# A change to a kernel

A Trainium2 kernel in Tile. Each change is traced through the code before it is run; then its result is given, and at the end why.

## The inputs

From the reference program:

~~~python
kernel_name = 'mk_xattn_ffn_d2_seqx_r4_7c2863'
~~~

The reference program's inputs, by name, type and shape:

~~~text
x: float32 [8, 256, 256]
ctx_768: float32 [8, 256, 192]
mask_BxS2_bf1: bool [8, 256]
L0_xattn_Wq: float32 [256, 256]
L0_xattn_Wk: float32 [192, 256]
L0_xattn_Wv: float32 [192, 256]
L0_xattn_Wo: float32 [256, 256]
L0_ffn_norm_gamma: float32 [256]
L0_ffn_slot_norm_gamma: float32 [256]
L0_ffn_slot_embeds: float32 [8, 128, 256]
L0_ffn_w1: float32 [8, 256, 1024]
L0_ffn_b1: float32 [8, 1024]
L0_ffn_w2: float32 [8, 1024, 256]
L0_ffn_b2: float32 [8, 256]
L1_xattn_w_q: float32 [256, 1024]
L1_xattn_w_k: float32 [192, 1024]
L1_xattn_w_v: float32 [192, 1024]
L1_xattn_w_out: float32 [1024, 256]
L1_xattn_b_out: float32 [256]
L1_ffn_W_r: float32 [256, 256]
L1_ffn_W_k: float32 [256, 256]
L1_ffn_W_v: float32 [256, 256]
L1_ffn_mu_r: float32 [256]
L1_ffn_mu_k: float32 [256]
~~~

## The kernel

This version passes the check below. Parts that the changes do not touch are left out, as marked.

~~~python
from contextlib import ExitStack
import concourse.bass as bass
import concourse.tile as tile
from concourse import mybir
from concourse.masks import make_identity
from concourse._compat import with_exitstack
F32 = mybir.dt.float32
U8 = mybir.dt.uint8
AF = mybir.ActivationFunctionType
ALU = mybir.AluOpType
AX = mybir.AxisListType
P = 128
B, S, D, C = 8, 256, 256, 192
NT = B * S // P
H = 16
HD0, HD1 = 16, 64
DA = H * HD1
E, SL, HID = 8, 128, 1024
BIG = float(2.0**100)
EPS = 1e-5
def run_grouped(steps, background, pieces, order, size=2):
    background = list(background)
    groups = [steps[i : i + size] for i in range(0, len(steps), size)]
    depth = max(len(s) for s in steps)
    for n in range(len(groups) + depth - 1):
        for k in order:
            if k is None:
                for piece in background[:pieces]:
                    piece()
                background = background[pieces:]
            elif 0 <= n - k < len(groups):
                for step in groups[n - k]:
                    if k < len(step) and step[k] is not None:
                        step[k]()
    for piece in background:
        piece()
def run_pipeline(steps, background=(), per_tick=1):
    background = list(background)
    depth = max(len(s) for s in steps)
    for n in range(len(steps) + depth - 1):
        for k in range(depth):
            i = n - k
            if 0 <= i < len(steps) and k < len(steps[i]) and steps[i][k] is not None:
                steps[i][k]()
        for _ in range(per_tick):
            if background:
                background.pop(0)()
    for piece in background:
        piece()
@with_exitstack
def kernel_body(ctx: ExitStack, tc: tile.TileContext, a: dict, out: bass.AP):
    nc = tc.nc
# ... lines 53 to 59 stand in the diff
        tc.keep_in_program_order(nc.tensor.transpose(out, in_, ident))
# ... lines 61 to 71 stand in the diff
    ident = const.tile([P, P], F32, name="ident")
    gam = const.tile([P, 2], F32, name="gam")
    sgam = const.tile([P, 2], F32, name="sgam")
    b1 = const.tile([P, E, HID // P], F32, name="b1")
    anyk = const.tile([P, B], F32, name="anyk")
    epsb = const.tile([P, 1], F32, name="epsb")
    make_identity(nc, ident)
    nc.gpsimd.memset(epsb, EPS)
    def load_x(p):
        nc.sync.dma_start(
            x_sb[:, 4 * p : 4 * p + 4, :],
            a["x"][512 * p : 512 * (p + 1), :].rearrange("(t p) d -> p t d", p=P),
        )
    def ln_half(half, name):
        mv = stat.tile([P, 8, 2], F32, tag="mv", name=f"mv_{name}")
        for i in range(8):
            st = stat.tile([P, 6], F32, tag="bst", bufs=4, name=f"bst_{name}_{i}")
            nc.vector.bn_stats(st, x_sb[:, half * 8 + i, :])
            nc.vector.bn_aggr(mv[:, i, :], st)
        rstd = stat.tile([P, 8], F32, tag="rstd", name=f"rstd_{name}")
        nc.scalar.activation(rstd, mv[:, :, 1], AF.Sqrt, bias=epsb)
        nc.vector.reciprocal(rstd, rstd)
        return mv, rstd
    def ln_pair(p, name):
        mv = stat.tile([P, 4, 2], F32, tag="mvp", bufs=4, name=f"mvp_{name}")
        for i in range(4):
            st = stat.tile([P, 6], F32, tag="bst", bufs=4, name=f"bst_{name}_{i}")
            nc.vector.bn_stats(st, x_sb[:, 4 * p + i, :])
            nc.vector.bn_aggr(mv[:, i, :], st)
        rstd = stat.tile([P, 4], F32, tag="rstdp", bufs=4, name=f"rstdp_{name}")
        nc.scalar.activation(rstd, mv[:, :, 1], AF.Sqrt, bias=epsb)
        nc.vector.reciprocal(rstd, rstd)
        return mv, rstd
    def normed(b, mv, scl, name, of=8):
        xh = work.tile([P, 2, D], F32, tag="xh", bufs=3, name=f"xh_{name}_{b}")
        for t in range(2):
            i = (2 * b + t) % of
            nc.vector.tensor_scalar(
                xh[:, t, :],
                x_sb[:, 2 * b + t, :],
                mv[:, i, 0:1],
                scl[:, i : i + 1],
                ALU.subtract,
                ALU.mult,
            )
        return xh
    def transposed(xh, name, turn=None):
        pt = ps_mm(f"pt_{name}")
        for c in range(2):
            for t in range(2):
                (turn or free_transpose)(
                    pt[:, c * 256 + t * P : c * 256 + (t + 1) * P],
                    xh[:, t, c * P : (c + 1) * P])
        return pt.rearrange("p (c n) -> p c n", c=2)
    moe_stats = {}
    moe_pool = ExitStack()
    snT = moe_pool.enter_context(tc.tile_pool(name="snp", bufs=1)).tile(
        [P, 2, E * SL], F32, name="snT"
    )
# ... lines 131 to 142 stand in the diff
        maskb = w0.tile([P, B * S], U8, name="maskb")
        nc.scalar.dma_start(maskb, a["mask"].partition_broadcast(P))
        wq = w0.tile([P, 2, 512], F32, name="wq")
        nc.scalar.dma_start(wq, a["wq0"].rearrange("(c p) f -> p c f", p=P))
        cq = w0.tile([P, 1], F32, name="cq")
        nc.scalar.dma_start(cq, a["cq"])
# ... lines 149 to 166 stand in the diff
        nc.vector.tensor_reduce(
            anyk, maskb.rearrange("p (b k) -> p b k", b=B), AX.X, ALU.max
        )
        ssq = stat.tile([P, E], F32, tag="ssq", bufs=1, name="ssq")
        def slot_sum(e):
            sq = work.tile([P, 2, D], F32, tag="xh", bufs=3, name=f"sq_{e}")
            nc.vector.tensor_tensor(sq[:, 0, :], se[:, e, :], se[:, e, :], ALU.mult)
            nc.vector.tensor_reduce(ssq[:, e : e + 1], sq[:, 0, :], AX.X, ALU.add)
        def slot_scale():
            nc.scalar.activation(ssq, ssq, AF.Sqrt)
            nc.vector.tensor_scalar(ssq, ssq, 1e-12, None, ALU.max)
            nc.vector.reciprocal(ssq, ssq)
            nc.vector.tensor_scalar(ssq, ssq, 16.0, None, ALU.mult)
        def slot_piece(e2):
            sn = work.tile([P, 2, D], F32, tag="xh", bufs=3, name=f"sn_{e2}")
            for t in range(2):
                e = 2 * e2 + t
                nc.vector.tensor_scalar(
                    sn[:, t, :], se[:, e, :], ssq[:, e : e + 1], None, ALU.mult
                )
            pt = transposed(sn, f"sn_{e2}", transpose)
            for c in range(2):
                nc.vector.tensor_scalar(
                    snT[:, c, e2 * 256 : (e2 + 1) * 256],
                    pt[:, c, :],
                    sgam[:, c : c + 1],
# ... lines 193 to 406 stand in the diff
        def routing(g):
            CT = pm.tile([P, 2, E, S], F32, tag="CT", bufs=2, name=f"CT_{g}")
            rzn = stat.tile([P, 4], F32, tag="rzn", bufs=2, name=f"rzn_{g}")
            slots = [
                pm.tile([P, 2, 2, SL], F32, tag="se", bufs=18, name=f"slots_{g}_{e}")
                for e in range(E)
            ]
            mv, rstd = moe_stats[g]
            scl = stat.tile([P, 4], F32, tag="scl", bufs=2, name=f"scl_{g}")
            def scales():
                nc.vector.tensor_tensor(scl, rstd, rstd, ALU.mult)
                nc.vector.tensor_tensor(scl, scl, mv[:, :, 1], ALU.mult)
                nc.scalar.activation(scl, scl, AF.Sqrt, scale=float(D))
                nc.vector.tensor_scalar(scl, scl, 1e-12, None, ALU.max)
                nc.vector.reciprocal(scl, scl)
                nc.vector.scalar_tensor_tensor(scl, scl, 16.0, rstd, ALU.mult, ALU.mult)
            steps = []
            for bl in range(2):
                b = 2 * g + bl
                st = {}
                def prepare(b=b, st=st):
                    st["xh"] = normed(b, mv, scl, "moe", of=4)
                    pt = transposed(st["xh"], f"xm_{b}")
                    xnT = pm.tile([P, 2, S], F32, tag="xnT", name=f"xnT_{b}")
                    for c in range(2):
                        nc.vector.tensor_scalar(
                            xnT[:, c, :], pt[:, c, :], gam[:, c : c + 1], None, ALU.mult
                        )
                    st["xnT"] = xnT
                def by_token(t, b=b, bl=bl, st=st):
                    pl = ps_big(f"ln_{b}_{t}")
# ... lines 438 to 446 left out
                    nm = stat.tile([P, 4], F32, tag="nm", bufs=4, name=f"nmn_{b}_{t}")
                    nc.vector.tensor_reduce(nm[:, 0:1], pl, AX.X, ALU.max, negate=True)
                    en = pm.tile([P, 1024], F32, tag="em", bufs=4, name=f"en_{b}_{t}")
                    z = stat.tile([P, 4], F32, tag="zm", bufs=4, name=f"zn_{b}_{t}")
                    nc.scalar.activation(
                        en, pl, AF.Exp, bias=nm[:, 0:1], accum_out=z[:, 0:1]
                    )
                    nc.vector.reciprocal(rzn[:, 2 * bl + t : 2 * bl + t + 1], z[:, 0:1])
                    st[f"en{t}"] = en
                    for m in range(2):
                        lg = pm.tile([P, 512], F32, tag="lg", bufs=6, name=f"lg_{b}_{t}_{m}")
                        nc.vector.tensor_copy(lg, pl[:, m * 512 : (m + 1) * 512])
                        st[f"lg{t}{m}"] = lg
                def turn_token(t, b=b, bl=bl, st=st):
                    for m in range(2):
                        pt = ps_mm(f"ptn_{b}_{t}_{m}")
                        for i in range(4):
                            e = 4 * m + i
                            nc.tensor.transpose(
                                pt[:, i * P : (i + 1) * P],
# ... lines 467 to 473 left out
                def by_slot(q, b=b, st=st):
# ... lines 475 to 482 left out
                    nm = stat.tile([P, 4], F32, tag="nm", bufs=4, name=f"nms_{b}_{q}")
# ... lines 484 to 487 left out
                    for i in range(4):
                        nc.scalar.activation(
# ... lines 490 to 492 left out
                            bias=nm[:, i : i + 1],
                            accum_out=z[:, i : i + 1],
# ... lines 495 to 500 left out
                def turn_slot(q, b=b, st=st):
                    dt = pm.tile([P, 2, 512], F32, tag="dt", bufs=2, name=f"dt_{b}_{q}")
                    for t in range(2):
                        pt = ps_mm(f"pts_{b}_{q}_{t}")
# ... lines 505 to 542 left out
            pieces = [scales]
# ... lines 544 to 550 left out
        def experts(g, slots):
# ... lines 552 to 594 left out
            def piece(e, hc):
                up(e, hc)
                if late:
                    late.pop(0)()
                if hc == HID // P - 1:
                    late.extend(lambda k=k: down(e, k) for k in range(8))
# ... lines 601 to 620 left out
        def finish(g, eos, CT, rzn):
            pieces = [
                lambda bl=bl, t=t: combine(g, bl, t, eos, CT, rzn)
# ... lines 624 to 629 left out
        pieces, slots, CT, rzn = routing(0)
        for piece in pieces:
            piece()
        ending = []
        for g in range(4):
# ... lines 635 to 637 left out
            if g < 3:
                moe_stats[g + 1] = ln_pair(g + 1, f"moe_{g + 1}")
                pieces, slots, CT, rzn = routing(g + 1)
# ... lines 641 to 648 left out
        for piece in late + ending:
# ... lines 650 to 652 left out
    with ExitStack() as l1:
        w1p = l1.enter_context(tc.tile_pool(name="w1p", bufs=1))
        p1 = l1.enter_context(tc.tile_pool(name="p1", bufs=2))
        wq = w1p.tile([P, 2, DA], F32, name="wq1")
        nc.sync.dma_start(wq, a["wq1"].rearrange("(c p) f -> p c f", p=P))
        wk = w1p.tile([P, 2, DA], F32, name="wk1")
        nc.sync.dma_start(wk[:, 0, :], a["wk1"][0:P, :])
        nc.sync.dma_start(wk[0:64, 1, :], a["wk1"][P:C, :])
        wv = w1p.tile([P, 2, DA], F32, name="wv1")
        nc.sync.dma_start(wv[:, 0, :], a["wv1"][0:P, :])
        nc.sync.dma_start(wv[0:64, 1, :], a["wv1"][P:C, :])
        wo = w1p.tile([P, DA // P, D], F32, name="wo1")
        nc.gpsimd.memset(wk[64:65, 1, :], 0.0)
        nc.gpsimd.memset(wv[64:65, 1, :], 0.0)
        nc.sync.dma_start(wo, a["wo1"].rearrange("(c p) f -> p c f", p=P))
        bo = w1p.tile([P, D], F32, name="bo1")
        nc.sync.dma_start(bo, a["bo1"].partition_broadcast(P))
        def proj1(b):
            QT = p1.tile([P, 8, S], F32, tag="QT", bufs=2, name=f"QT1_{b}")
            KT = p1.tile([P, 8, S], F32, tag="KT", bufs=2, name=f"KT1_{b}")
            V = p1.tile([P, 2, DA], F32, tag="V", bufs=2, name=f"V1_{b}")
            xT = p1.tile([P, 2, S], F32, tag="xT", bufs=1, name=f"xT1_{b}")
            tok = slice(S * b, S * (b + 1))
            def xt_piece():
                mv, rstd = xat_stats[b // 2]
                pt = transposed(normed(b, mv, rstd, "l1", of=4), f"x1_{b}", transpose)
                nc.vector.tensor_copy(xT, pt)
                for t in range(2):
                    nc.gpsimd.tensor_tensor(
                        x_sb[:, 2 * b + t, :], x_sb[:, 2 * b + t, :], bo, ALU.add
                    )
            def q_piece(t2):
                pq = ps_mm(f"q1_{b}_{t2}").rearrange("p (t n) -> p t n", t=2)
                for i in range(2):
                    t = 2 * t2 + i
                    for c in range(2):
                        matmul(
                            pq[:, i, :],
                            lhsT=wq[:, c, t * P : (t + 1) * P],
                            rhs=xT[:, c, :],
                            start=(c == 0),
                            stop=(c == 1),
                        )
                nc.vector.tensor_scalar(
                    QT[:, 2 * t2 : 2 * t2 + 2, :], pq, HD1**-0.5, None, ALU.mult
                )
            def k_piece(t2):
                pk = ps_mm(f"k1_{b}_{t2}").rearrange("p (t n) -> p t n", t=2)
                for i in range(2):
                    t = 2 * t2 + i
                    matmul(
                        pk[:, i, :],
                        lhsT=wk[:, 0, t * P : (t + 1) * P],
                        rhs=ctx0T[:, tok],
                        start=True,
                        stop=False,
                    )
                    matmul(
                        pk[:, i, :],
                        lhsT=wk[0:65, 1, t * P : (t + 1) * P],
                        rhs=ctx1T[0:65, tok],
                        start=False,
                        stop=True,
                    )
                nc.scalar.copy(KT[:, 2 * t2 : 2 * t2 + 2, :], pk)
            def v_piece(u, m):
                pv = ps_mm(f"v1_{b}_{u}_{m}")
                t0 = S * b + u * P
                cols = slice(m * 512, (m + 1) * 512)
                matmul(
                    pv, lhsT=ctx0T[:, t0 : t0 + P], rhs=wv[:, 0, cols], start=True, stop=False
                )
                matmul(
                    pv, lhsT=ctx1T[0:65, t0 : t0 + P], rhs=wv[0:65, 1, cols], start=False, stop=True
                )
                if m == 0:
                    nc.scalar.copy(V[:, u, cols], pv)
# ... lines 730 to 738 stand in the diff
            blk = {}
            for t in range(8):
                tag = f"1_{b}_{t}"
                st = {}
                def scores(t=t, tag=tag, st=st):
                    sc = ps_big(f"sc_{tag}").rearrange("p (h q k) -> p h q k", h=2, q=2)
                    for qb in range(2):
                        for i in range(2):
                            r = slice(64 * i, 64 * i + 64)
                            matmul(
                                sc[:, i, qb, :],
                                lhsT=QT[r, t, qb * P : (qb + 1) * P],
                                rhs=KT[r, t, :],
                                start=True,
                                stop=True,
                            )
                    nm = stat.tile([P, 2, 2], F32, tag="nm1", bufs=4, name=f"nm_{tag}")
                    nc.vector.tensor_reduce(nm, sc, AX.X, ALU.max, negate=True)
                    ex = p1.tile([P, 2, 2, S], F32, tag="ex", bufs=4, name=f"ex_{tag}")
                    z = stat.tile([P, 2, 2], F32, tag="z1", bufs=4, name=f"z_{tag}")
                    for qb in range(2):
                        for i in range(2):
                            nc.scalar.activation(
                                ex[:, i, qb, :],
                                sc[:, i, qb, :],
                                AF.Exp,
                                bias=nm[:, i, qb : qb + 1],
                                accum_out=z[:, i, qb : qb + 1],
                            )
                    st["ex"], st["z"] = ex, z
                def norm(tag=tag, st=st):
                    rz = stat.tile([P, 2, 2], F32, tag="rz1", bufs=4, name=f"rz_{tag}")
                    nc.vector.reciprocal(rz, st["z"])
                    ex = st["ex"].rearrange("p h q k -> p (h q) k")
                    nc.gpsimd.tensor_tensor(
                        ex,
                        ex,
                        rz.rearrange("p h q -> p (h q)").unsqueeze(2).to_broadcast([P, 4, S]),
                        ALU.mult,
                    )
                def transposes(tag=tag, st=st):
                    et = p1.tile([P, 2, 2, S], F32, tag="et", bufs=4, name=f"et_{tag}")
                    for i in range(2):
                        pt = ps_mm(f"pe_{tag}_{i}").rearrange("p (c q) -> p c q", c=2)
                        for qb in range(2):
                            for c in range(2):
                                transpose(
                                    pt[:, c, qb * P : (qb + 1) * P],
                                    st["ex"][:, i, qb, c * P : (c + 1) * P])
                        nc.vector.tensor_copy(et[:, i, :, :], pt)
                    st["et"] = et
                def values(t=t, tag=tag, st=st):
                    if t == 0:
                        blk["ot"] = p1.tile([P, 8, S], F32, tag="ot", bufs=2, name=f"ot_{tag}")
                    if t % 2 == 0:
                        blk["o"] = ps_o(f"o_{tag}").rearrange("p (t q) -> p t q", t=2)
                    for c in range(2):
                        for i in range(2):
                            h = 2 * t + i
                            matmul(
                                blk["o"][64 * i : 64 * i + 64, t % 2, :],
                                lhsT=V[:, c, h * HD1 : (h + 1) * HD1],
                                rhs=st["et"][:, i, c, :],
                                start=(c == 0),
                                stop=(c == 1),
                            )
                    if t % 2 == 1:
                        nc.scalar.copy(blk["ot"][:, t - 1 : t + 1, :], blk["o"])
                def project(tag=tag):
                    po = ps_mm(f"po_{tag}").rearrange("p (q d) -> p q d", q=2)
                    for qb in range(2):
                        for c in range(8):
                            matmul(
                                po[:, qb, :],
                                lhsT=blk["ot"][:, c, qb * P : (qb + 1) * P],
                                rhs=wo[:, c, :],
                                start=(c == 0),
                                stop=(c == 7),
                            )
                    nc.vector.tensor_tensor(
                        x_sb[:, 2 * b : 2 * b + 2, :], po, x_sb[:, 2 * b : 2 * b + 2, :], ALU.add
                    )
# ... lines 821 to 827 left out
        ops, pieces = proj1(0)
        for piece in pieces:
            piece()
        steps, background = [], []
        for b in range(B):
            steps += steps1(b, *ops)
            if b < B - 1:
                ops, pieces = proj1(b + 1)
# ... lines 836 to 838 left out
        background = [f or (lambda: None) for f in background]
        background.insert(80, half1)
        run_grouped(steps, background, 4, (0, 3, None, 1, 2))
    with ExitStack() as l1f:
# ... lines 843 to 854 left out
        steps = []
        for b in range(B):
            st = {}
            def mix(b=b, st=st):
                mv, rstd = ffn_stats[b // 4]
                pt = transposed(normed(b, mv, rstd, "ffn"), f"xf_{b}")
# ... lines 861 to 879 left out
            def keys(b=b, st=st):
                pk = ps_mm(f"pk_{b}")
# ... lines 882 to 907 left out
            def values(b=b, st=st):
                pv = ps_mm(f"pv_{b}")
                for t in range(2):
                    for d in range(2):
                        nc.tensor.matmul(
                            pv[:, t * D : (t + 1) * D],
                            lhsT=st["ka"][:, d, t * P : (t + 1) * P],
                            rhs=wts["wvT"][:, d, :],
                            start=(d == 0),
                            stop=(d == 1),
                        )
                y = pf_.tile([P, 2, D], F32, tag="y", name=f"y_{b}")
                yf = y.rearrange("p t d -> p (t d)")
                nc.vector.tensor_tensor(yf, pv, st["rs"], ALU.mult)
                nc.gpsimd.tensor_tensor(
                    yf, yf, x_sb[:, 2 * b : 2 * b + 2, :].rearrange("p t d -> p (t d)"), ALU.add
                )
                nc.sync.dma_start(
                    out[S * b : S * (b + 1), :].rearrange("(t p) d -> p t d", p=P), y
                )
            steps.append([mix, keys, values])
        run_pipeline(steps)
def _layout(i):
    import numpy as np
    f = lambda k: np.asarray(i[k])
    cols = lambda v: np.ascontiguousarray(v.reshape(2, P).T)
# ... lines 934 to 938 left out
    cq = np.zeros((P, 1), np.float32)
# ... lines 940 to 983 left out
~~~

## The check

Each version is built for the chip and then run in the instruction-level simulator with its race detector on. The run must end, and the outputs must be finite and agree with the reference within bounds. A version can fail by a data race, a semaphore race, a deadlock, NaN or inf, wrong values, a read of memory that it has not written, or a refusal by the build. The simulator fills memory that was never written with NaN and refuses most reads of bytes that still belong to an earlier tile. Tile gives a tile its slot at its first write; tiles of one tag take their slots in the order in which the code first writes them, while other ready work may be reordered; a deadlock over slots is found when the kernel is built. The race detector takes semaphore waits and drains, with what follows from them, as order. Queue order serves between TensorE's matmuls and transposes, except in the row-tile case below; on another engine it does not order a compute instruction's write after an earlier compute instruction's read, whatever the distance. It also counts as data races, when nothing orders them, two engines on one PSUM bank and 32-partition quadrant, reads included; two matmuls from different row tiles of one tiling mode into one bank and quadrant; and two Pool instructions in which different Q7 cores both read or both write the same 16 partitions, the cores being counted from each operand's start partition. A wait on an engine's compute instruction covers its earlier compute instructions. Most reads of SBUF or PSUM bytes last written under another tensor's name are refused, padding included.

## Change 1, to the kernel above

~~~diff
--- before.py
+++ after.py
@@ -53,7 +53,7 @@
     const = ctx.enter_context(tc.tile_pool(name="const", bufs=1))
     stat = ctx.enter_context(tc.tile_pool(name="stat", bufs=2))
     work = ctx.enter_context(tc.tile_pool(name="work", bufs=2))
-    ps = ctx.enter_context(tc.tile_pool(name="ps", bufs=1, space=bass.MemoryType.PSUM))
+    psum = {}
     def matmul(out, lhsT, rhs, start, stop):
         tc.keep_in_program_order(nc.tensor.matmul(out, lhsT=lhsT, rhs=rhs, start=start, stop=stop))
     def transpose(out, in_):
@@ -61,11 +61,11 @@
     def free_transpose(out, in_):
         nc.tensor.transpose(out, in_, ident)
     def ps_big(name):
-        return ps.tile([P, 1024], F32, tag="big", bufs=2, name=name)
+        return psum["pool"].tile([P, 1024], F32, tag="big", bufs=2, name=name)
     def ps_mm(name):
-        return ps.tile([P, 512], F32, tag="mm", bufs=3, name=name)
+        return psum["pool"].tile([P, 512], F32, tag="mm", bufs=3, name=name)
     def ps_o(name):
-        return ps.tile([P, 512], F32, tag="o", bufs=1, name=name)
+        return psum["pool"].tile([P, 512], F32, tag="o", bufs=1, name=name)
     x_sb = const.tile([P, NT, D], F32, name="x_sb")
     ctx0T = const.tile([P, B * S], F32, name="ctx0T")
     ctx1T = const.tile([P, B * S], F32, name="ctx1T")
@@ -131,12 +131,17 @@
     with ExitStack() as l0:
         w0 = l0.enter_context(tc.tile_pool(name="w0", bufs=1))
         p0 = l0.enter_context(tc.tile_pool(name="p0", bufs=2))
+        psum["pool"] = l0.enter_context(
+            tc.tile_pool(name="ps0", bufs=1, space=bass.MemoryType.PSUM)
+        )
         def load_ctx(p):
             cols = slice(512 * p, 512 * (p + 1))
             nc.sync.dma_start(ctx0T[:, cols], a["ctxT"][0:P, cols])
             nc.sync.dma_start(ctx1T[0:64, cols], a["ctxT"][P:C, cols])
         wk = w0.tile([P, 2, 512], F32, name="wk")
         nc.scalar.dma_start(wk[:, 0, :], a["wk0"][0:P, :])
+        nc.vector.memset(wk[64:66, 1, :], 0.0)
+        nc.vector.memset(wk[64:66, 1, HD0 + 1 : 512 : 32], 1.0)
         nc.scalar.dma_start(wk[0:65, 1, :], a["wk0"][P : C + 1, :])
         load_ctx(0)
         load_x(0)
@@ -149,18 +154,24 @@
         wv = w0.tile([P, 2, D], F32, name="wv")
         nc.sync.dma_start(wv[:, 0, :], a["wv0"][0:P, :])
         nc.sync.dma_start(wv[0:64, 1, :], a["wv0"][P:C, :])
-        nc.gpsimd.memset(wv[64:65, 1, :], 0.0)
+        nc.gpsimd.memset(wv[64:66, 1, :], 0.0)
         for p in range(1, 4):
             load_x(p)
         for p in range(1, 4):
             load_ctx(p)
-        wo = w0.tile([P, 2, D], F32, name="wo")
-        nc.sync.dma_start(wo, a["wo0"].rearrange("(c p) f -> p c f", p=P))
+        wo = w0.tile([P, 4, D], F32, name="wo")
+        nc.gpsimd.memset(wo, 0.0)
+        for j in range(4):
+            nc.sync.dma_start(
+                wo[32 * j : 32 * j + HD0, :, :],
+                a["wo0"].rearrange("(t j d) f -> j d t f", t=4, j=4)[j],
+            )
         se = w0.tile([P, E, D], F32, name="se")
         nc.sync.dma_start(se, a["slots"].rearrange("e s d -> s e d"))
         nc.sync.dma_start(gam, a["gamma"])
         nc.sync.dma_start(sgam, a["sgamma"])
         nc.sync.dma_start(b1, a["b1"])
+        nc.vector.memset(ctx1T[64:66, :], 1.0)
         nc.vector.tensor_scalar(
             ctx1T[64:65, :], maskb[64:65, :], -1.0, BIG, ALU.add, ALU.mult
         )
@@ -193,214 +204,213 @@
                     None,
                     ALU.mult,
                 )
-        Vs = [w0.tile([P, 4, H // 2, 3, HD0], F32, name=f"V0_{i}") for i in range(2)]
+        Vs = [w0.tile([P, 2, H, 32], F32, name=f"V0_{i}") for i in range(3)]
         for v in Vs:
-            nc.gpsimd.memset(v[:, :, :, 1, :], 0.0)
-        def proj0(p):
-            QT = p0.tile([P, 4, 512], F32, tag="QT", name=f"QT0_{p}")
-            KT = p0.tile([P, 4, 512], F32, tag="KT", name=f"KT0_{p}")
-            V = Vs[p % 2]
-            xT = p0.tile([P, 2, 512], F32, tag="xT", name=f"xT0_{p}")
-            tok = slice(512 * p, 512 * (p + 1))
-            def xt_piece(bl):
-                b = 2 * p + bl
+            nc.gpsimd.memset(v[:, :, :, HD0:32], 0.0)
+            nc.gpsimd.memset(v[:, :, :, HD0 : HD0 + 1], 1.0)
+        NMs = [w0.tile([P, 2, 4, P], F32, name=f"NM0_{i}") for i in range(2)]
+        for m in NMs:
+            nc.gpsimd.memset(m, 0.0)
+        def proj0(b):
+            to = {}
+            tok = slice(S * b, S * (b + 1))
+            def begin():
+                to["QT"] = p0.tile([P, 4, S], F32, tag="QT", bufs=3, name=f"QT0_{b}")
+                to["KT"] = p0.tile([P, 4, S], F32, tag="KT", bufs=3, name=f"KT0_{b}")
+                to["V"] = Vs[b % 3]
+                to["xT"] = p0.tile([P, 2, S], F32, tag="xT", bufs=2, name=f"xT0_{b}")
+            def xt_piece():
                 mv, rstd = stats0[b // 2]
                 pt = transposed(normed(b, mv, rstd, "l0", of=4), f"x0_{b}", transpose)
-                nc.vector.tensor_copy(xT[:, :, bl * S : (bl + 1) * S], pt)
-            def q_piece(t):
-                pq = ps_mm(f"q0_{p}_{t}")
-                for c in range(2):
+                nc.vector.tensor_copy(to["xT"], pt)
+            def q_piece(t2):
+                pq = ps_mm(f"q0_{b}_{t2}").rearrange("p (t n) -> p t n", t=2)
+                for i in range(2):
+                    t = 2 * t2 + i
+                    for c in range(2):
+                        matmul(
+                            pq[:, i, :],
+                            lhsT=wq[:, c, t * P : (t + 1) * P],
+                            rhs=to["xT"][:, c, :],
+                            start=(c == 0),
+                            stop=(c == 1),
+                        )
+                nc.vector.tensor_scalar(
+                    to["QT"][:, 2 * t2 : 2 * t2 + 2, :], pq, HD0**-0.5, cq, ALU.mult, ALU.add
+                )
+            def k_piece(t2):
+                pk = ps_mm(f"k0_{b}_{t2}").rearrange("p (t n) -> p t n", t=2)
+                for i in range(2):
+                    t = 2 * t2 + i
                     matmul(
-                        pq,
-                        lhsT=wq[:, c, t * P : (t + 1) * P],
-                        rhs=xT[:, c, :],
-                        start=(c == 0),
-                        stop=(c == 1),
-                    )
-                nc.vector.tensor_scalar(
-                    QT[:, t, :], pq, HD0**-0.5, cq, ALU.mult, ALU.add
-                )
-            def k_piece(t):
-                pk = ps_mm(f"k0_{p}_{t}")
-                matmul(
-                    pk, lhsT=wk[:, 0, t * P : (t + 1) * P], rhs=ctx0T[:, tok], start=True, stop=False
-                )
-                matmul(
-                    pk,
-                    lhsT=wk[0:65, 1, t * P : (t + 1) * P],
-                    rhs=ctx1T[0:65, tok],
-                    start=False,
-                    stop=True,
-                )
-                for bl in range(2):
-                    cols = slice(bl * S, (bl + 1) * S)
-                    nc.vector.tensor_scalar(
-                        KT[:, t, cols],
-                        pk[:, cols],
-                        anyk[:, 2 * p + bl : 2 * p + bl + 1],
-                        None,
-                        ALU.mult,
-                    )
-            def v_piece(u):
-                pv = ps_mm(f"v0_{p}_{u}")
+                        pk[:, i, :],
+                        lhsT=wk[:, 0, t * P : (t + 1) * P],
+                        rhs=ctx0T[:, tok],
+                        start=True,
+                        stop=False,
+                    )
+                    matmul(
+                        pk[:, i, :],
+                        lhsT=wk[0:66, 1, t * P : (t + 1) * P],
+                        rhs=ctx1T[0:66, tok],
+                        start=False,
+                        stop=True,
+                    )
+                nc.scalar.activation(
+                    to["KT"][:, 2 * t2 : 2 * t2 + 2, :], pk, AF.Copy, scale=anyk[:, b : b + 1]
+                )
+            def v_piece():
+                pv = ps_mm(f"v0_{b}")
                 for w in range(2):
-                    t0 = 512 * p + (2 * u + w) * P
+                    t0 = S * b + w * P
                     o = pv[:, w * D : (w + 1) * D]
                     matmul(
                         o, lhsT=ctx0T[:, t0 : t0 + P], rhs=wv[:, 0, :], start=True, stop=False
                     )
                     matmul(
-                        o, lhsT=ctx1T[0:65, t0 : t0 + P], rhs=wv[0:65, 1, :], start=False, stop=True
+                        o, lhsT=ctx1T[0:66, t0 : t0 + P], rhs=wv[0:66, 1, :], start=False, stop=True
                     )
                 for w in range(2):
                     nc.scalar.copy(
-                        V[:, 2 * u + w, :, 0:3:2, :],
-                        pv[:, w * D : (w + 1) * D].rearrange(
-                            "p (i e d) -> p i e d", i=H // 2, e=2
-                        ),
-                    )
-            pieces = [lambda bl=bl: xt_piece(bl) for bl in range(2)]
-            pieces += [lambda t=t: q_piece(t) for t in range(4)]
-            pieces += [lambda t=t: k_piece(t) for t in range(4)]
-            pieces += [lambda u=u: v_piece(u) for u in range(2)]
-            return (QT, KT, V), pieces
-        def steps0(p, QT, KT, V):
-            steps = []
-            for bl in range(2):
-                b = 2 * p + bl
-                blk = {}
-                for n in range(8):
-                    t, u = n // 2, n % 2
-                    heads = (4 * t + u, 4 * t + u + 2)
-                    tag = f"0_{b}_{n}"
-                    st = {}
-                    def scores(n=n, t=t, u=u, heads=heads, tag=tag, st=st, blk=blk, b=b, bl=bl):
-                        if n == 0:
-                            blk["Z"] = stat.tile([P, 2, H], F32, tag="Z0", bufs=2, name=f"Z_{tag}")
-                        sc = ps_big(f"sc_{tag}").rearrange("p (h q k) -> p h q k", h=2, q=2)
-                        for qb in range(2):
-                            for i in range(2):
-                                j = u + 2 * i
-                                r = slice(32 * j, 32 * j + HD0 + 1)
-                                q0 = bl * S + qb * P
-                                matmul(
-                                    sc[:, i, qb, :],
-                                    lhsT=QT[r, t, q0 : q0 + P],
-                                    rhs=KT[r, t, bl * S : (bl + 1) * S],
-                                    start=True,
-                                    stop=True,
-                                )
-                        nm = stat.tile([P, 2, 2], F32, tag="nm0", bufs=4, name=f"nm_{tag}")
-                        nc.vector.tensor_reduce(nm, sc, AX.X, ALU.max, negate=True)
-                        ex = p0.tile([P, 2, 2, S], F32, tag="ex", bufs=4, name=f"ex_{tag}")
-                        for qb in range(2):
-                            for i, h in enumerate(heads):
-                                nc.scalar.activation(
-                                    ex[:, i, qb, :],
-                                    sc[:, i, qb, :],
-                                    AF.Exp,
-                                    bias=nm[:, i, qb : qb + 1],
-                                    accum_out=blk["Z"][:, qb, h : h + 1],
-                                )
-                        st["ex"] = ex
-                    def transposes(tag=tag, st=st):
-                        et = p0.tile([P, 2, 2, S], F32, tag="et", bufs=4, name=f"et_{tag}")
-                        for i in range(2):
-                            pt = ps_mm(f"pe_{tag}_{i}").rearrange("p (c q) -> p c q", c=2)
-                            for qb in range(2):
-                                for c in range(2):
-                                    transpose(
-                                        pt[:, c, qb * P : (qb + 1) * P],
-                                        st["ex"][:, i, qb, c * P : (c + 1) * P])
-                            nc.vector.tensor_copy(et[:, i, :, :], pt)
-                        st["et"] = et
-                    def values(n=n, t=t, u=u, tag=tag, st=st, blk=blk, bl=bl):
-                        if n == 0:
-                            blk["o"] = ps_o(f"o_{tag}")
-                        for c in range(2):
-                            for i in range(2):
-                                pair = 2 * t + i
-                                g, half = pair % 4, pair // 4
-                                v = V[:, 2 * bl + c, pair, u : u + 2, :]
-                                matmul(
-                                    blk["o"][32 * g : 32 * g + 32, half * S : (half + 1) * S],
-                                    lhsT=v.rearrange("p e d -> p (e d)"),
-                                    rhs=st["et"][:, i, c, :],
-                                    start=(u == 0 and c == 0),
-                                    stop=(u == 1 and c == 1),
-                                )
-                    def weights(tag=tag, blk=blk):
-                        rz = stat.tile([P, 2, H], F32, tag="rz0", bufs=2, name=f"rz_{tag}")
-                        nc.vector.reciprocal(rz, blk["Z"])
-                        rb = p0.tile([P, 2, D], F32, tag="rb", bufs=1, name=f"rb_{tag}")
-                        nc.gpsimd.tensor_copy(
-                            rb.rearrange("p q (h d) -> p q h d", h=H),
-                            rz.unsqueeze(3).to_broadcast([P, 2, H, HD0]),
-                        )
-                        pz = ps_mm(f"pz_{tag}").rearrange("p (c q) -> p c q", c=2)
-                        for half in range(2):
-                            for qb in range(2):
-                                transpose(
-                                    pz[:, half, qb * P : (qb + 1) * P],
-                                    rb[:, qb, half * P : (half + 1) * P])
-                        zb = p0.tile([P, 2, S], F32, tag="zb", bufs=1, name=f"zb_{tag}")
-                        nc.scalar.copy(zb, pz)
-                        blk["zb"] = zb
-                    def scale(tag=tag, blk=blk):
-                        ot = p0.tile([P, 2, S], F32, tag="ot", bufs=2, name=f"ot_{tag}")
-                        nc.vector.tensor_tensor(
-                            ot, blk["o"].rearrange("p (c q) -> p c q", c=2), blk["zb"], ALU.mult
-                        )
-                        blk["ot"] = ot
-                    def project(tag=tag, blk=blk, b=b):
-                        po = ps_mm(f"po_{tag}").rearrange("p (q d) -> p q d", q=2)
-                        for qb in range(2):
-                            for half in range(2):
-                                matmul(
-                                    po[:, qb, :],
-                                    lhsT=blk["ot"][:, half, qb * P : (qb + 1) * P],
-                                    rhs=wo[:, half, :],
-                                    start=(half == 0),
-                                    stop=(half == 1),
-                                )
-                        nc.vector.tensor_tensor(
-                            x_sb[:, 2 * b : 2 * b + 2, :],
-                            po,
-                            x_sb[:, 2 * b : 2 * b + 2, :],
-                            ALU.add,
-                        )
-                    if n < 7:
-                        steps.append([scores, transposes, values])
-                    else:
-                        def last_transposes(transposes=transposes, weights=weights):
-                            transposes()
-                            weights()
-                        def last_values(values=values, scale=scale):
-                            values()
-                            scale()
-                        steps.append([scores, last_transposes, last_values, project])
-            return steps
+                        to["V"][:, w, :, 0:HD0],
+                        pv[:, w * D : (w + 1) * D].rearrange("p (h d) -> p h d", h=H),
+                    )
+            pieces = [xt_piece]
+            pieces += [lambda t=t: k_piece(t) for t in range(2)]
+            pieces += [v_piece]
+            pieces += [lambda t=t: q_piece(t) for t in range(2)]
+            return to, begin, pieces
+        def scores(q, k):
+            sc = psum["pool"].tile(
+                [P, 4, 2, S], F32, tag="sc", bufs=1, name="sc_" + "_".join(map(str, q or k))
+            )
+            if k:
+                b, t, kc = k
+                to = tos[b]
+                for j in range(4):
+                    r = slice(32 * j, 32 * j + HD0 + 2)
+                    matmul(
+                        sc[:, j, 1, :],
+                        lhsT=to["KT"][r, t, kc * P : (kc + 1) * P],
+                        rhs=to["QT"][r, t, :],
+                        start=True,
+                        stop=True,
+                    )
+            if q:
+                b, t, qb = q
+                for j in range(4):
+                    r = slice(32 * j, 32 * j + HD0 + 1)
+                    matmul(
+                        sc[:, j, 0, :],
+                        lhsT=tos[b]["QT"][r, t, qb * P : (qb + 1) * P],
+                        rhs=tos[b]["KT"][r, t, :],
+                        start=True,
+                        stop=True,
+                    )
+            if k:
+                ex = p0.tile([P, 4, S], F32, tag="ex", bufs=7, name="ex_" + "_".join(map(str, k)))
+                nc.scalar.activation(ex, sc[:, :, 1, :], AF.Exp)
+                to[f"ex{k[1]}{k[2]}"] = ex
+            if q:
+                nc.vector.tensor_reduce(
+                    NMs[(2 * b + t // 2) % 2][:, qb, t, HD0 + 1 : P : 32],
+                    sc[:, :, 0, :],
+                    AX.X,
+                    ALU.max,
+                    negate=True,
+                )
+        def pair_maxima(b, t2, to):
+            pt = ps_mm(f"nm_{b}_{t2}").rearrange("p (t q) -> p t q", t=2)
+            nm = NMs[(2 * b + t2) % 2]
+            for i in range(2):
+                for qb in range(2):
+                    transpose(pt[:, i, qb * P : (qb + 1) * P], nm[:, qb, 2 * t2 + i, :])
+            qt = to["QT"][:, 2 * t2 : 2 * t2 + 2, :]
+            nc.vector.tensor_tensor(qt, pt, qt, ALU.add)
+        def values(b, t2, to):
+            po = ps_o(f"o_{b}_{t2}").rearrange("p (t q) -> p t q", t=2)
+            for i in range(2):
+                t = 2 * t2 + i
+                for kc in range(2):
+                    for j in range(4):
+                        matmul(
+                            po[32 * j : 32 * j + 32, i, :],
+                            lhsT=to["V"][:, kc, 4 * t + j, :],
+                            rhs=to[f"ex{t}{kc}"][:, j, :],
+                            start=(kc == 0),
+                            stop=(kc == 1),
+                        )
+            if t2 == 0:
+                to["ot"] = p0.tile([P, 4, S], F32, tag="ot", bufs=2, name=f"ot_{b}")
+            zs = p0.tile([P, 2, S], F32, tag="zs", bufs=2, name=f"zs_{b}_{t2}")
+            nc.vector.stream_shuffle(zs, po, [HD0] * 32)
+            ot = to["ot"][:, 2 * t2 : 2 * t2 + 2, :]
+            nc.scalar.copy(ot, po)
+            nc.vector.reciprocal(zs, zs)
+            nc.gpsimd.tensor_tensor(ot, ot, zs, ALU.mult)
+        def project(b, qb, to):
+            if qb == 0:
+                to["po"] = ps_mm(f"po_{b}").rearrange("p (q d) -> p q d", q=2)
+            for t in range(4):
+                matmul(
+                    to["po"][:, qb, :],
+                    lhsT=to["ot"][:, t, qb * P : (qb + 1) * P],
+                    rhs=wo[:, t, :],
+                    start=(t == 0),
+                    stop=(t == 3),
+                )
+            if qb == 1:
+                nc.vector.tensor_tensor(
+                    x_sb[:, 2 * b : 2 * b + 2, :],
+                    to["po"],
+                    x_sb[:, 2 * b : 2 * b + 2, :],
+                    ALU.add,
+                )
+        whole = {}
+        def at(h, f):
+            whole.setdefault(h, []).append(f)
         stats0 = [ln_pair(0, "l0_0")]
-        ops, pieces = proj0(0)
-        for piece in pieces[6:10] + pieces[10:] + pieces[:6]:
-            piece()
+        tos = []
+        for b in range(B):
+            to, begin, pieces = proj0(b)
+            tos.append(to)
+            if b == 0:
+                begin()
+                for k in (1, 2, 3, 0, 4, 5):
+                    pieces[k]()
+            else:
+                at(8 * b - 8, begin)
+                for k in range(6):
+                    at(8 * b - 7 + k, pieces[k])
         stats0 += [ln_pair(p, f"l0_{p}") for p in range(1, 4)]
-        steps, background = [], []
-        for p in range(4):
-            steps += steps0(p, *ops)
-            if p < 3:
-                ops, pieces = proj0(p + 1)
-                background += pieces + [None] * (16 - len(pieces))
-            else:
-                background += [lambda e2=e2: slot_piece(e2) for e2 in range(4)]
-        for e in range(E):
-            background[12 + 16 * (e // 4) + e % 4] = lambda e=e: slot_sum(e)
-        def half0():
+        def finish_slots():
             moe_stats[0] = ln_pair(0, "moe_0")
             slot_scale()
-        background = [f or (lambda: None) for f in background]
-        background.insert(45, half0)
-        run_grouped(steps, background, 2, (0, 3, None, 1, 2))
+        for e in range(E):
+            at(9 + e, lambda e=e: slot_sum(e))
+        at(34, finish_slots)
+        for e2 in range(4):
+            at(58 + e2, lambda e2=e2: slot_piece(e2))
+        for b in range(B):
+            for qb in range(2):
+                at(8 * b + 15 + qb, lambda b=b, qb=qb: project(b, qb, tos[b]))
+        for h in range(8 * B + 9):
+            q, k = [
+                (i // 8, i % 8 // 2, i % 2) if 0 <= i < 8 * B else None for i in (h, h - 6)
+            ]
+            if q or k:
+                scores(q, k)
+            k = h - 4
+            if k % 4 == 0 and 0 <= k < 8 * B:
+                pair_maxima(k // 8, k % 8 // 4, tos[k // 8])
+            for f in whole.get(h, ()):
+                f()
+            k = h - 9
+            if k % 4 == 0 and 0 <= k < 8 * B:
+                values(k // 8, k % 8 // 4, tos[k // 8])
+    psum["pool"] = ctx.enter_context(
+        tc.tile_pool(name="ps", bufs=1, space=bass.MemoryType.PSUM)
+    )
     xat_stats = {}
     with ExitStack() as l0f:
         pm = l0f.enter_context(tc.tile_pool(name="pm", bufs=2))
@@ -730,9 +740,9 @@
                 else:
                     nc.vector.tensor_copy(V[:, u, cols], pv)
             pieces = [xt_piece]
-            pieces += [lambda t=t: q_piece(t) for t in range(4)]
             pieces += [lambda t=t: k_piece(t) for t in range(4)]
             pieces += [lambda u=u, m=m: v_piece(u, m) for u in range(2) for m in range(2)]
+            pieces += [lambda t=t: q_piece(t) for t in range(4)]
             return (QT, KT, V), pieces
         def steps1(b, QT, KT, V):
             steps = []
~~~

### Trace

1. Inventory, in diff order.
 - The `ps` pool leaves the head of the kernel; `ps_big`, `ps_mm` and `ps_o` look up `psum["pool"]`. Layer 0 opens `ps0`, and `ps` opens in `ctx` after layer 0.
 - `wk` rows 64:66 get memsets, with ones at columns 17, 49, ...; `wv` rows 64:66 become zero; `wo` becomes [P,4,D]; `ctx1T[64:66]` is set to 1.
 - Layer 0 is rewritten: `Vs` (3), `NMs` (2), `proj0(b)`, `scores`, `pair_maxima`, `values`, `project`, and a loop over `h` from 0 to 72. Tags are `sc` (1), `mm` (3), `o` (1), `QT`/`KT` (3), `ex` (7), `ot`, `zs` and `xT` (2).
 - Layer 1: in `proj1`, the four `q_piece` entries move from before the k and v pieces to the end.

2. PSUM space. `sc` is [4,2,256] fp32 = 8192 bytes, four banks; `mm` takes three and `o` one, so eight. Afterwards `ps` has `big` 2×2 + 3 + 1 = 8, with `ps0` closed by then. It fits.

3. Do row tiles collide in `sc`? Head `j` uses rows `32*j` onward and writes `sc[:, j, ...]`, exactly bank j. Both the k half and the q half of bank j come from row tile j. Each matmul is a complete group, so a second `start=True` hurts no partial sum. The ACT and DVE reads share banks inside one tile, and Tile orders same-bank pairs of engines within a tensor. Closed.

4. The extra row. `wk` is zeroed, given ones, then the DMA of `wk[0:65, 1, :]` replaces rows through 64, leaving row 65. `ctx1T` row 65 stays 1 because the mask `tensor_scalar` writes only 64:65. So KT row 32j+17 is anyk. QT row 17 receives the transposed `-max` in `pair_maxima`; the other NM columns are zero from the memset. With anyk 0, all scores and maxima are zero and exp gives 1. Values hold.

5. Layer 0 order. For i=0..3, q scores run at h=0..3; `pair_maxima` runs at h=4, k scores at h=6..9, `values` at h=9 after `scores`. The q score at h=4 writes the other NM, index `(2*b + t//2) % 2` = 1. Batch 1: `begin` at h=0, pieces at 1..6, q scores from 8. Last: k i=63 at h=69, `values` k=60 at h=69, `project(7,1)` at h=72. Seven `ex` slots: tile n is written at n+6, while tile n-7 is last read by n+2. Closed.

6. `values` writes all 128 partitions of `po` for both i; column 16 of V is ones, so partition 32j+16 holds the sum. `stream_shuffle` takes one PSUM input. Pool multiplies `ot` and `zs`, both in SBUF. `wo` is zero outside 16 rows per quadrant, and its j,d,t,f view matches head 4t+j. `moe_stats[0]` at h=34 follows `project(1,1)` at h=24. SBUF: `w0` grows by 10 KiB, `p0` goes from 80 to 68 KiB, so there is no growth.

7. Layer 1, new piece list: index 0 xt, 1..4 k, 5..8 v, 9..12 q; before, q was 1..4, k 5..8, v 9..12. `run_grouped(steps, background, 4, (0, 3, None, 1, 2))` takes four pieces per tick, after stages 0 and 3 and before stages 1 and 2. Eight steps per batch in groups of two is four ticks, thus 16 background entries per batch. The padding lines are left out; `background.insert(80, half1)` agrees with 16 entries, and the removed layer 0 code padded at the end. Padding at the end is taken as likely, not shown.

8. Does V's slot come free in time? `V` has `bufs=2`, so V of batch 2 needs V of batch 0 released. Batch 0 is groups 0..3; group 3 runs `values` (stage 2) at tick 5. Batch 2's pieces are entries 16..28: tick 4 takes xt, k0, k1, k2; tick 5 takes k3, v(0,0), v(0,1), v(1,0). Stage None precedes stages 1 and 2 in tick 5, so three v pieces are written before the last readers of batch 0's V. Before the change, tick 5 took entries 4..7 (q3 and k0..k2), and v came at tick 6, after those reads.

9. Does that only delay, or close a cycle? Each v piece does `pv = ps_mm(...)`, two matmuls, then a copy to `V`. The matmuls do not need V, so three `pv` tiles take all three `mm` slots. Their copies, on ACT for m=0 and DVE for m=1, all write V of batch 2 and wait for batch 0's slot. Next in tick 5 stage 1 runs `transposes` of group 4: `pt = ps_mm(f"pe_{tag}_{i}")`, needing an `mm` slot that frees only after a v copy. Stage 2 then holds group 3's `values`, whose matmuls are V's last readers.

10. Could `values` overtake the transposes? Both go through wrappers using `tc.keep_in_program_order`, as do the v matmuls, so TensorE takes v, transposes, values in that order. The cycle is: v copy waits for group 3 `values`; `values` waits behind group 4's transposes; those wait for an `mm` slot; that waits for a v copy. No engine choice breaks it.

11. Remaining layer 1 moves. KT and QT of batch 0 are last read by `scores` at tick 3, before batch 2's pieces; `xT` with one buffer is rewritten only after the earlier q pieces. No second fault there.

12. Weighing. The layer 0 rewrite closes in these steps. The moved q pieces pull three v pieces into the tick just before the last reads of the old V, exactly filling `mm`. If the unseen padding puts pieces first, the build finds a slot deadlock on every schedule; leading padding would shift v to tick 6 and remove it. The forecast is a deadlock found when the kernel is built.

Verdict before the run: it deadlocks (chance of passing: 20 in 100).

### Result

The version deadlocked.

~~~text
DeadlockException: Deadlock detected!
Tile xh_l1_6_7460 (needed by I-7461, InstTensorScalarPtr from kernel.py::109) is waiting for a slot of tag 'xh' of pool 'work' (bufs=3); all of that tag's slots are held by xh_l1_3_6334, xh_l1_4_6700, xh_l1_5_7066.
Tile V1_2_5612 (needed by I-6074, InstTensorCopy from kernel.py::739) is waiting for a slot of tag 'V' of pool 'p1' (bufs=2); all of that tag's slots are held by V1_0_5529, V1_1_5608.
Tile pe_1_1_0_0_6084 (needed by I-6085, InstMatmult from kernel.py::60) is waiting for a slot of tag 'mm' of pool 'ps' (bufs=3); all of that tag's slots are held by v1_2_0_0_6071, v1_2_0_1_6075, v1_2_1_0_6079.
If the tiles on a line above must be live at the same time, raise bufs= for their tag or give some of them another tag.
  line 990, in kernel: with _tile.TileContext(nc) as tc:
~~~

## Trying a fix

Steps 8 to 10 found it: `V1_2` waits for the slot of `V1_0`, and `pe_1_1_0_0` for `mm`, held by three `v1_2` tiles. The waiting `xh_l1_6` follows. A repair must return the v pieces to entries 9..12; q between k and v does.

~~~diff
--- before.py
+++ after.py
@@ -742,6 +742,6 @@
             pieces = [xt_piece]
             pieces += [lambda t=t: k_piece(t) for t in range(4)]
+            pieces += [lambda t=t: q_piece(t) for t in range(4)]
             pieces += [lambda u=u, m=m: v_piece(u, m) for u in range(2) for m in range(2)]
-            pieces += [lambda t=t: q_piece(t) for t in range(4)]
             return (QT, KT, V), pieces
         def steps1(b, QT, KT, V):
~~~

With likely trailing padding, batch 2 gets xt and k0..k2 at tick 4, k3 and q0..q2 at tick 5, q3 and v from tick 6, after the last reads of `V1_0`. KT and QT of batch 0 were last read at tick 3. No buffer is added, and k still precedes q. The remaining risk is a fault in the layer 0 rewrite that the failed build hid, such as the `stream_shuffle` from PSUM; a pass is likely. Chance of passing: 85 in 100.

The patched version passed the check.

The run confirms that no slot deadlock is left and that the layer 0 rewrite passes; the patched version was not run on a chip. The patch cures the fault for the check; it gives up q after v, but k still precedes q. "A repair must return the v pieces to entries 9..12" is too strict: entry 8 already falls in tick 6, and a third `V` buffer would break the cycle too, if SBUF has room for it. The trailing padding was a guess at left-out lines. That `transposes` is stage 1 and `values` stage 2 in layer 1 also rests on left-out lines (821 to 827); the message fits it, since `pe_1_1_0_0` of group 4 comes right behind three `v1_2` tiles.

## Why change 1 failed

Tiles of one tag are first written in code order, and kept TensorE work does not overtake. A piece that must wait for old readers therefore may not hold the last slots needed by work ahead of those readers. The check's account of Tile and `tc.keep_in_program_order` give this rule. Before the change, the four q pieces ahead of v protected these lines: v began at tick 6.

On a chip. The build stops while the instructions are being ordered, so no program exists and nothing reaches a chip.

The trace in hindsight. The forecast was right, and steps 8 to 10 decided it. The result bears out step 7's guess as far as it matters: padding on left-out lines does not come first, or v would have started at tick 6. The recount in step 8 holds: "tick 5 took entries 4..7 (q3 and k0..k2)" before the change, and "entries 16..28" for batch 2, since the insert at index 80 lies later. Layer 0's rewrite was not simulated in the failing version, whose build stopped; the patched version keeps it and passes, in line with step 12's "The layer 0 rewrite closes in these steps".

To carry over. When background pieces are reordered in a tick pipeline, recount which tick writes each rotating tile, and check whether pieces stalled on its slot can hold every slot of a tag that program-ordered work ahead of the old tile's last readers needs.
